# Finer-grained start and end of the combine phase: first pair load, last projection, final adds and output stores

A Trainium2 kernel in raw Bass, reviewed for correctness before it was run.

## The reference

~~~python
import numpy as np
import jax
import jax.numpy as jnp
def _softmax(x, axis=-1):
    return jax.nn.softmax(x, axis=axis)
def _gelu(x):
    return jax.nn.gelu(x, approximate=True)
def _silu(x):
    return jax.nn.silu(x)
def _sigmoid(x):
    return jax.nn.sigmoid(x)
def _layernorm(x, axis=-1, eps=1e-05):
    m = jnp.mean(x, axis=axis, keepdims=True)
    v = jnp.var(x, axis=axis, keepdims=True)
    return (x - m) / jnp.sqrt(v + eps)
def _scatter_add(tgt, idx, src, axis=0):
    return tgt.at[idx].add(src)
def _segment_sum(src, seg, n):
    return jax.ops.segment_sum(src, seg, n)
kernel_name = 'mk_adaln_ffn_d1_seqx_r4_ca6032'
def setup_inputs(seed: int=0):
    np.random.seed(seed)
    _w = jnp.asarray
    def _rec_inputs():
        import jax
        import jax.numpy as jnp
        _rk = jax.random.key(seed)
        x = -0.0003929 + 0.9999 * jax.random.normal(jax.random.fold_in(_rk, 1), (8, 512, 256), jnp.float32)
        _lenS = 512 - jax.random.randint(jax.random.fold_in(_rk, 7), (8,), 0, max(1, 512 // 4) + 1, jnp.int32)
        _lenS2 = 512 - jax.random.randint(jax.random.fold_in(_rk, 8), (8,), 0, max(1, 512 // 4) + 1, jnp.int32)
        cond_256 = -0.0209273 + 1.04763 * jax.random.normal(jax.random.fold_in(_rk, 11), (8, 64), jnp.float32)
        return (x, cond_256)
    x, cond_256 = _rec_inputs()
    def _L0_cond_setup():
        import jax, jax.numpy as jnp
        import numpy as np
        EPS = 1e-08
        def hamilton(q1, q2):
            w1, x1, y1, z1 = (q1[..., i, :] for i in range(4))
            w2, x2, y2, z2 = (q2[..., i, :] for i in range(4))
            w = w1 * w2 - x1 * x2 - y1 * y2 - z1 * z2
            x = w1 * x2 + x1 * w2 + y1 * z2 - z1 * y2
            y = w1 * y2 - x1 * z2 + y1 * w2 + z1 * x2
            z = w1 * z2 + x1 * y2 - y1 * x2 + z1 * w2
            return jnp.stack([w, x, y, z], axis=-2)
        def _normalize(q):
            return q / jnp.sqrt(jnp.sum(q * q, axis=0, keepdims=True) + EPS)
        key = jax.random.key(seed)
        k1, k2, k3, k4 = jax.random.split(key, 4)
        B, T, d_model = (4, 1024, 256)
        quat_dim = d_model // 4
        x = jax.random.normal(k1, (B, T, d_model), dtype=jnp.float32)
        q_left = jax.random.normal(k2, (4, quat_dim), dtype=jnp.float32)
        q_right = jax.random.normal(k3, (4, quat_dim), dtype=jnp.float32)
        spectral_gate = jax.random.uniform(k4, (1, 1, 1, quat_dim), dtype=jnp.float32)
        return {'x': x, 'q_left': q_left, 'q_right': q_right, 'spectral_gate': spectral_gate}
    _L0_cond_all = _L0_cond_setup()
    _L0_cond_in = {k: v for k, v in _L0_cond_all.items() if k in ('q_right', 'spectral_gate')}
    del _L0_cond_all
    def _L0_ffn_setup():
        import jax, jax.numpy as jnp
        import numpy as np
        D_IN, D_H, D_OUT = (256, 256, 256)
        D_MOE = 1024
        N_EXPERTS = 8
        TOP_K = 2
        key = jax.random.key(seed)
        ks = jax.random.split(key, 10)
        s = lambda d: 1.0 / np.sqrt(d)
        x = jax.random.normal(ks[0], (2, 512, D_IN), dtype=jnp.float32)
        W_in = jax.random.normal(ks[1], (D_IN, D_H), dtype=jnp.float32) * s(D_IN)
        b_in = jnp.zeros((D_H,), jnp.float32)
        W_gate = jax.random.normal(ks[2], (D_H, N_EXPERTS), dtype=jnp.float32) * s(D_H)
        b_gate = jnp.zeros((N_EXPERTS,), jnp.float32)
        W1 = jax.random.normal(ks[3], (N_EXPERTS, D_H, D_MOE), dtype=jnp.float32) * s(D_H)
        b1 = jnp.zeros((N_EXPERTS, D_MOE), jnp.float32)
        W2 = jax.random.normal(ks[4], (N_EXPERTS, D_MOE, D_H), dtype=jnp.float32) * s(D_MOE)
        b2 = jnp.zeros((N_EXPERTS, D_H), jnp.float32)
        W_out = jax.random.normal(ks[5], (D_H, D_OUT), dtype=jnp.float32) * s(D_H)
        b_out = jnp.zeros((D_OUT,), jnp.float32)
        return {'x': x, 'W_in': W_in, 'b_in': b_in, 'W_gate': W_gate, 'b_gate': b_gate, 'W1': W1, 'b1': b1, 'W2': W2, 'b2': b2, 'W_out': W_out, 'b_out': b_out}
    _L0_ffn_all = _L0_ffn_setup()
    _L0_ffn_in = {k: v for k, v in _L0_ffn_all.items() if k in ('W_in', 'b_in', 'W_gate', 'b_gate', 'W1', 'b1', 'W2', 'b2', 'W_out', 'b_out')}
    del _L0_ffn_all
    return {'x': x, 'cond_256': cond_256, 'L0_cond_q_right': _L0_cond_in['q_right'], 'L0_cond_spectral_gate': _L0_cond_in['spectral_gate'], 'L0_ffn_W_in': _L0_ffn_in['W_in'], 'L0_ffn_b_in': _L0_ffn_in['b_in'], 'L0_ffn_W_gate': _L0_ffn_in['W_gate'], 'L0_ffn_b_gate': _L0_ffn_in['b_gate'], 'L0_ffn_W1': _L0_ffn_in['W1'], 'L0_ffn_b1': _L0_ffn_in['b1'], 'L0_ffn_W2': _L0_ffn_in['W2'], 'L0_ffn_b2': _L0_ffn_in['b2'], 'L0_ffn_W_out': _L0_ffn_in['W_out'], 'L0_ffn_b_out': _L0_ffn_in['b_out']}
def reference(x, cond_256, L0_cond_q_right, L0_cond_spectral_gate, L0_ffn_W_in, L0_ffn_b_in, L0_ffn_W_gate, L0_ffn_b_gate, L0_ffn_W1, L0_ffn_b1, L0_ffn_W2, L0_ffn_b2, L0_ffn_W_out, L0_ffn_b_out):
    import jax
    import jax.numpy as jnp
    def _L0_cond_ref(x, q_left, q_right, spectral_gate):
        import jax, jax.numpy as jnp
        import numpy as np
        EPS = 1e-08
        def hamilton(q1, q2):
            w1, x1, y1, z1 = (q1[..., i, :] for i in range(4))
            w2, x2, y2, z2 = (q2[..., i, :] for i in range(4))
            w = w1 * w2 - x1 * x2 - y1 * y2 - z1 * z2
            x = w1 * x2 + x1 * w2 + y1 * z2 - z1 * y2
            y = w1 * y2 - x1 * z2 + y1 * w2 + z1 * x2
            z = w1 * z2 + x1 * y2 - y1 * x2 + z1 * w2
            return jnp.stack([w, x, y, z], axis=-2)
        def _normalize(q):
            return q / jnp.sqrt(jnp.sum(q * q, axis=0, keepdims=True) + EPS)
        B, T, d_model = x.shape
        quat_dim = d_model // 4
        x_quat = x.reshape(B, T, 4, quat_dim)
        x_spectral = jnp.fft.fft(x_quat, axis=1)
        x_filtered = jnp.fft.ifft(x_spectral * spectral_gate, axis=1).real.astype(x.dtype)
        q_left_n = _normalize(q_left)
        q_right_n = _normalize(q_right)
        conj_sign = jnp.array([1.0, -1.0, -1.0, -1.0], dtype=x.dtype)[:, None]
        q_right_conj = q_right_n * conj_sign
        x_right = hamilton(x_filtered, q_right_conj)
        x_rotated = hamilton(q_left_n, x_right)
        return x_rotated.reshape(B, T, d_model)
    def _L0_ffn_ref(x, W_in, b_in, W_gate, b_gate, W1, b1, W2, b2, W_out, b_out):
        import jax, jax.numpy as jnp
        import numpy as np
        D_IN, D_H, D_OUT = (256, 256, 256)
        D_MOE = 1024
        N_EXPERTS = 8
        TOP_K = 2
        B, S, _ = x.shape
        h = x @ W_in + b_in
        t = h.reshape(B * S, -1)
        logits = t @ W_gate + b_gate
        probs = jax.nn.softmax(logits, axis=-1)
        topv, topi = jax.lax.top_k(probs, TOP_K)
        topv = topv / jnp.sum(topv, axis=-1, keepdims=True)
        route = jnp.zeros_like(probs).at[jnp.arange(t.shape[0])[:, None], topi].set(topv)
        mid = jax.nn.relu(jnp.einsum('nd,edh->neh', t, W1) + b1)
        eout = jnp.einsum('neh,ehd->ned', mid, W2) + b2
        moe_out = jnp.einsum('ne,ned->nd', route, eout)
        out = moe_out.reshape(B, S, -1) @ W_out + b_out
        return out
    x = x + _L0_ffn_ref(_L0_cond_ref(x, cond_256, L0_cond_q_right, L0_cond_spectral_gate), L0_ffn_W_in, L0_ffn_b_in, L0_ffn_W_gate, L0_ffn_b_gate, L0_ffn_W1, L0_ffn_b1, L0_ffn_W2, L0_ffn_b2, L0_ffn_W_out, L0_ffn_b_out)
    return x
_drawn_inputs = setup_inputs
def setup_inputs(seed=0):
    import zlib
    import numpy as np
    out = dict(_drawn_inputs(seed))
    spreads = {'L0_ffn_b_in': (0.0, 0.1),
     'L0_ffn_b_gate': (0.0, 0.1),
     'L0_ffn_b1': (0.0, 0.1),
     'L0_ffn_b2': (0.0, 0.1),
     'L0_ffn_b_out': (0.0, 0.1)}
    factors = {}
    for name, (base, spread) in spreads.items():
        noise = np.random.default_rng([zlib.crc32(name.encode()), seed]).standard_normal(out[name].shape)
        drawn = base * np.exp(spread * noise) if base else spread * noise
        out[name] = jnp.asarray(drawn.astype(out[name].dtype))
    for name, factor in factors.items():
        out[name] = (out[name] * factor).astype(out[name].dtype)
    return out
~~~

## The kernel before

This version passed the check below.

Parts that the change does not touch are left out, as marked.

~~~python
import concourse.bass as bass
from concourse import mybir
from contextlib import ExitStack
def moe_program(nc, x, cond, q_right, gate, W_in, b_in, W_gate, b_gate, W1, b1, W2, b2, W_out, b_out, out):
    f32, f16, bf16, i32 = mybir.dt.float32, mybir.dt.float16, mybir.dt.bfloat16, mybir.dt.int32
    ALU, ACT, AX = mybir.AluOpType, mybir.ActivationFunctionType, mybir.AxisListType
    P = 128
    N, D = x.shape
    E, _, F = W1.shape
    KD, KF = D // P, F // P
    NT = N // P
    K = 2
    TS = 256
    H = TS // P
    NTILE = (K * N + E * (TS - 1)) // TS
    NA = NTILE * H
    CH = D // 4
    NCOND = cond.shape[0]
    XG = 4
    NG = NT // XG
    NP = NT // 2
    LG = 2
    LQ4 = 4
    LT = NT // LG
    zbuf = nc.dram_tensor("z_by_token", (N, 2 * D), f16, kind="Internal").ap()
    ybuf = nc.dram_tensor("y_by_choice", (K * N + NTILE * TS, D), f32, kind="Internal").ap()
    ctx = ExitStack()
    with ctx:
        def sb(name, shape, dt):
            return ctx.enter_context(nc.sbuf_tensor(name, shape, dt))
        def sem(name):
            return ctx.enter_context(nc.semaphore(name))
        bank = [ctx.enter_context(nc.psum_tensor(f"bank{i}", [P, 512], f32)) for i in range(8)]
        FB = [bank[i] for i in (0, 1, 6, 7)]
        XB = [bank[i] for i in (2, 3)]
        YB = [bank[i] for i in (4, 5)]
        LB = [bank[i] for i in (6, 7)]
        LASTB = [bank[i] for i in (4, 3)]
        TB = [bank[i] for i in (2, 3)]
        ZB = [bank[i] for i in (0, 1, 4, 5)]
        w1s = sb("w1s", [P, E, 2, KD, F], f16)
        w2s = sb("w2s", [P, E, 2, KF, D], f16)
        ident = sb("ident", [P, P], f32)
        ident16 = sb("ident16", [P, P], f16)
        ones = sb("ones", [P, P], f32)
        ones16 = sb("ones16", [P, P], f16)
        ones3 = sb("ones3", [3, P], bf16)
        before = sb("before", [P, P], f16)
        mask = sb("mask", [P, CH], f32)
        iota_row = sb("iota_row", [P, P], f32)
        iota_e = sb("iota_e", [P, E], f32)
        t16 = sb("t16", [P, NT], f16)
        iota16 = sb("iota16", [P, P, 2], f16)
        widx = sb("widx", [P, K, 2], f32)
        dhalf = sb("dhalf", [P, 2 * K, NA], f32)
        dsum = sb("dsum", [P, NA], f32)
        pad_row = sb("pad_row", [P, NA], f32)
        scan_keep = sb("scan_keep", [P, E, NT], f32)
        qsrc = sb("qsrc", [P, 4 + NCOND + 1], f32)
        wgr = sb("wgr", [P, KD, E], f32)
        brow = sb("brow", [E * KF + KD, P], f32)
        bgr = sb("bgr", [1, E], f32)
        b2b = sb("b2b", [P, E, D], f32)
        boutb = sb("boutb", [P, D], f32)
        wout = sb("wout", [P, KD, D], f32)
        sgn = sb("sgn", [P, 6, 4], f32)
        lq = sb("lq", [P, 2, 4], f32)
        rq = sb("rq", [P, 4, 4], f32)
        coef = sb("coef", [P, 2, 4], f32)
        ctmp = sb("ctmp", [P, 2, 4, 4], f32)
        nrm = sb("nrm", [P, 8, 2], f32)
        qsq = sb("qsq", [P, 16], f32)
        wg = sb("wg", [P, KD, P // LQ4], f32)
# ... lines 74 to 93 left out
        TE = NT * E
# ... lines 95 to 144 left out
        RAW = KD * F
# ... lines 146 to 151 left out
        RG = (3 * KF + 2 * KD) * TS
        gx = region[:, RG:RG + 2 * H * D].bitcast(f16).rearrange("p (s h d) -> p s h d", s=2, h=H)
        ysb = region[:, RG + 2 * H * D:RG + 4 * H * D].rearrange("p (s h d) -> p s h d", s=2, h=H)
        RR = RG + 4 * H * D
# ... lines 156 to 160 left out
        CT = 2
        NS = NT // CT
        SF = CT * K * D
        fin1 = w1s[:, 1:E].bitcast(f32).rearrange("p e l k f -> p (e l k f)")
        fin2 = w2s[:, 1:E].bitcast(f32).rearrange("p e l k f -> p (e l k f)")
        NF1 = (E - 1) * KD * F // SF
        def pairs(i):
            at = fin1[:, i * SF:(i + 1) * SF] if i < NF1 else fin2[:, (i - NF1) * SF:(i - NF1 + 1) * SF]
            return at.rearrange("p (t k d) -> p t k d", t=CT, k=K)
        ztok, y1r = (fin2[:, (NS - NF1 + i) * SF:(NS - NF1 + i + 1) * SF].rearrange(
            "p (s t d) -> p s t d", s=2, t=CT) for i in range(2))
        zt = fin2[:, (NS - NF1 + 2) * SF:(NS - NF1 + 3) * SF].rearrange("p (s t k c) -> p s t k c", s=2, t=CT, k=KD)
        XC = NT // 4
        xres = [region[:, RR:RR + XC * D], region[:, RR + XC * D:RR + 2 * XC * D],
                w1s[:, 0].bitcast(f32).rearrange("p l k f -> p (l k f)"),
                w2s[:, 0].bitcast(f32).rearrange("p l k f -> p (l k f)")]
        def residual(i):
            c, q = divmod(i, XC // CT)
            return xres[c][:, q * CT * D:(q + 1) * CT * D].rearrange("p (t d) -> p t d", t=CT)
        s_q, s_win, s_small, s_late = sem("q_loaded"), sem("win_loaded"), sem("small_loaded"), sem("late_loaded")
        s_gt = sem("gate_loaded")
# ... lines 182 to 206 left out
        s_exp = sem("exp_ready")
        s_m = sem("choices_ready")
        s_rank = sem("ranks_product")
        s_ord = sem("expert_order_ready")
        s_oh = sem("column_onehots_ready")
        s_ohu = sem("row_onehots_ready")
        s_ohp = sem("onehots_multiplied")
        s_te = sem("tile_ranks_ready")
        s_idx = sem("slot_map_ready")
        s_zn = sem("z_norm_ready")
        s_zt1, s_zt2 = sem("z_norm_transposed"), sem("z_norm_top_ready")
        s_zm = sem("z_norm_max_product")
        s_sq1, s_sq2 = sem("w1_squared"), sem("w2_squared")
        s_sp, s_s = sem("norms_summed"), sem("powers_ready")
        s_wh, s_wl = sem("weights_high"), sem("weights_low")
        s_bsq = sem("b1_squared")
        s_xmx, s_xm1 = sem("x_max_ready"), sem("x_max_transposed")
        s_xm2, s_xm3 = sem("x_top_ready"), sem("x_top_spread")
        s_wsq = sem("weff_squared")
        s_sx = sem("z_scale_ready")
        s_zlo = sem("z_split")
        s_ho = sem("exponents_ready")
        s_tab = sem("tables_ready")
        s_g = [sem(f"rows_gathered{i}") for i in range(2)]
        s_xd = [sem(f"rows_turned{i}") for i in range(2)]
        s_f = [sem(f"first_rows_gathered{i}") for i in range(H)]
        s_r0p = sem("first_rows_transposed")
        s_r0h, s_r0l = sem("first_rows_high"), sem("first_rows_low")
        s_mp = sem("mid_product")
        s_mf = sem("mid_relu")
        s_mh, s_mq = sem("mid_high"), sem("mid_split")
        s_yp, s_ys = sem("y_product"), sem("y_ready")
        s_sc = [sem(f"rows_scattered{i}") for i in range(2)]
        s_yi = [sem(f"pairs_loaded{i}") for i in range(NS)]
        s_y1 = sem("first_choice_scaled")
        s_z = sem("choices_mixed")
        s_zp = sem("mix_transposed")
        s_zt = sem("mix_copied")
        s_op = sem("out_product")
        s_xb = sem("x_plus_bias")
        s_o = sem("out_ready")
        s_xf = [sem(f"residual_loaded{i}") for i in range(4)]
        s_st = sem("out_stored")
        block = ctx.enter_context(nc.Block())
        x_t = x.rearrange("(t p) d -> p t d", p=P)
        out_t = out.rearrange("(t p) d -> p t d", p=P)
        z_t = zbuf.rearrange("(t p) d -> p t d", p=P)
        y_t = ybuf[0:K * N, :].rearrange("(t p k) d -> p t k d", p=P, k=K)
        def quarter(j, i):
            if i < 2:
                return raw1[:, i, :], w1s[:, j, 0, i, :], w1s[:, j, 1, i, :], s12[:, j, 0:1].bitcast(f32)
            k = slice((i - 2) * KF // 2, (i - 1) * KF // 2)
            return tuple(a.rearrange("p k d -> p (k d)") for a in (raw2[:, k], w2s[:, j, 0, k], w2s[:, j, 1, k])
                         ) + (s12[:, j, 1:2].bitcast(f32),)
        def later(i, n):
            return not isinstance(i, int) or i >= n
        GT = NT * P * K // TS // E
        def tiles(eng, step):
            for a in range(GT):
                step(a, a % 2, 0, a)
            with eng.Fori(1, E - 1) as g:
                for t in range(GT):
                    step(g * GT + t, t % 2, g, t)
            for a in range((E - 1) * GT, NTILE):
                step(a, a % 2, a // GT, a % GT)
        def combine(step):
            for i in range(NS):
                step(i, i % 2)
        XB0 = 30
        def load_channels(eng, half):
            rows = slice(half * CH, (half + 1) * CH)
            with nc.allow_non_contiguous_dma(reason="a few hundred words, one per channel"):
                eng.dma_start(qsrc[rows, 4:4 + NCOND], cond.rearrange("c q -> q c")).then_inc(s_q, 16)
                eng.dma_start(qsrc[rows, 0:4], q_right.rearrange("c q -> q c")).then_inc(s_q, 16)
                eng.dma_start(qsrc[rows, 4 + NCOND:5 + NCOND], gate.rearrange("c q -> q c")).then_inc(s_gt, 16)
        @block.sync
        def _(sp):
# ... lines 284 to 289 left out
            sp.dma_start(bgr[:], b_gate.rearrange("(a e) -> a e", a=1)).then_inc(s_small, 16)
            sp.dma_start(wout[:], W_out.rearrange("(k p) n -> p k n", p=P)).then_inc(s_late, 16)
            sp.dma_start(boutb[:], b_out.partition_broadcast(P)).then_inc(s_late, 16)
            def load_w1(j):
# ... lines 294 to 310 left out
                                 ).then_inc(s_xd[a % 2], 16)
            def load_residual():
                sp.wait_ge(s_wl, 4 * E)
                sp.wait_ge(s_yp, N // TS + 1)
                for c in range(4):
                    sp.dma_start(xres[c].rearrange("p (t d) -> p t d", t=XC), x_t[:, c * XC:(c + 1) * XC, :]
                                 ).then_inc(s_xf[c], 16)
            def store_z(i):
                sp.wait_ge(s_zlo, i + 1)
                sp.dma_start(z_t[:, 2 * i:2 * i + 2, :], zst[:, i % 4].rearrange("p t l d -> p t (l d)")
                             ).then_inc(s_zst[i % 4], 16)
            for i in range(2):
                store_z(i)
            sp.wait_ge(s_ord, 1)
            load_w1(0)
            load_w2(0)
            for i in range(2, NP):
                store_z(i)
            sp.wait_ge(s_f[H - 1], 16)
            load_w1(1)
            turn(1)
            load_w2(1)
            for a in range(NTILE):
                if a + 2 < NTILE:
                    turn(a + 2)
                j = a // GT + 2
                if a % GT == 1 and j < E:
                    load_w1(j)
                if a % GT == 2 and j < E:
                    load_w2(j)
                if a == XB0 - 3:
                    load_residual()
            sp.wait_ge(s_sc[0], 16 * H * ((NTILE + 1) // 2))
            sp.wait_ge(s_sc[1], 16 * H * (NTILE // 2))
            for i in range(NS):
                sp.dma_start(pairs(i), y_t[:, i * CT:(i + 1) * CT]).then_inc(s_yi[i], 16)
            sp.wait_ge(s_st, 16 * NS)
        @block.gpsimd
        def _(pool):
            chain = [0]
            def link(ins):
                chain[0] += 1
                ins.then_inc(s_pc, 1)
                pool.wait_ge(s_pc, chain[0])
            g = nc.gpsimd
            link(g.memset(ident[:], 0.0))
            g.affine_select(out=ident[:], in_=ident[:], compare_op=ALU.not_equal, fill=1.0, base=0,
                            pattern=[[-1, P]], channel_multiplier=1).then_inc(s_id, 1)
            pool.wait_ge(s_id, 1)
            link(g.memset(mask[:], 0.0))
            link(g.affine_select(out=mask[:], in_=mask[:], compare_op=ALU.not_equal, fill=1.0, base=0,
                                 pattern=[[-1, CH]], channel_multiplier=1))
            g.affine_select(out=mask[:], in_=mask[:], compare_op=ALU.not_equal, fill=1.0, base=-CH,
                            pattern=[[-1, CH]], channel_multiplier=1).then_inc(s_mask, 1)
            link(g.memset(before[:], -1.0))
            link(g.affine_select(out=before[:], in_=before[:], compare_op=ALU.is_ge, fill=0.0, base=0,
                                 pattern=[[-1, P]], channel_multiplier=1))
            g.tensor_copy(ident16[:], ident[:])
            g.memset(ones[:], 1.0)
            g.memset(ones16[:], 1.0)
            g.memset(ones3[:], 1.0)
            g.memset(wg[:], 0.0)
            g.iota(iota_row[:], [[1, P]], base=0, channel_multiplier=0, allow_small_or_imprecise_dtypes=True)
            g.iota(iota_e[:], [[1, E]], base=-E, channel_multiplier=0, allow_small_or_imprecise_dtypes=True)
            g.iota(t16[:], [[0, 2], [P, NT // 2]], base=1, channel_multiplier=1, allow_small_or_imprecise_dtypes=True)
            g.iota(iota16[:], [[1, P], [0, 2]], base=0, channel_multiplier=0, allow_small_or_imprecise_dtypes=True)
            g.iota(widx[:], [[1, K], [K * N // 2, 2]], base=0, channel_multiplier=0,
                   allow_small_or_imprecise_dtypes=True)
            g.iota(pad_row[:], [[P, NA]], base=K * N + 2, channel_multiplier=1,
                   allow_small_or_imprecise_dtypes=True)
            link(g.memset(scan_keep[:], 1.0))
# ... lines 382 to 408 left out
                g.tensor_tensor(b1p[:, j, :], bT[:, 0:E * KF].rearrange("p (e c) -> p e c", e=E)[
                    :, bass.ds(e, 1), :].rearrange("p e c -> p (e c)"),
                    cbits[:, 2, 1, j:j + 1].bitcast(f32).to_broadcast([P, KF]), ALU.mult).then_inc(s_tab, 1)
            def gather(a):
                for h in range(H):
                    at = src[:, 1, a * H + h:a * H + h + 1]
                    g.indirect_dma_start(out=gx[:, a % 2, h, :], out_offset=None, in_=zbuf,
                                         in_offset=bass.IndirectOffsetOnAxis(ap=at, axis=0)
                                         ).then_inc(s_g[a % 2] if a else s_f[h], 16)
            def scatter(a):
                for h in range(H):
                    pool.wait_ge(s_ys, a + 1 + h * (a == NTILE - 1))
                    at = dst[:, a * H + h:a * H + h + 1]
                    g.indirect_dma_start(out=ybuf, out_offset=bass.IndirectOffsetOnAxis(ap=at, axis=0),
                                         in_=ysb[:, a % 2, h, :], in_offset=None).then_inc(s_sc[a % 2], 16)
            pool.wait_ge(s_idx, 1)
            for q in range(4):
                pool.wait_ge(s_zst[q], 16 * (NT // 8))
            gather(0)
            gather(1)
            pool.wait_ge(s_ho, 1)
            table(0)
            for a in range(NTILE):
                if a + 2 < NTILE:
                    if a == 0:
                        pool.wait_ge(s_r0p, 1)
                    else:
                        pool.wait_ge(s_xd[a % 2], 16 * H * ((a + 1) // 2))
                    gather(a + 2)
                if a % GT == 2 and a // GT + 1 < E:
                    table(a // GT + 1)
                if a:
                    scatter(a - 1)
            scatter(NTILE - 1)
            for i in range(NS):
                pool.wait_ge(s_o, i + 1)
                pool.dma_start(out_t[:, i * CT:(i + 1) * CT, :], residual(i)).then_inc(s_st, 16)
        @block.scalar
        def _(act):
            s = nc.scalar
            load_channels(act, 1)
            for g in range(NG):
                act.dma_start(xin[:, g * XG:(g + 1) * XG], x_t[:, g * XG:(g + 1) * XG, :]).then_inc(s_x[g], 16)
            act.wait_ge(s_n2, 1)
            s.activation(nrm[:, 1, :], nrm[:, 0, :], ACT.Sqrt).then_inc(s_root, 1)
            def copy_xt(i):
                act.wait_ge(s_xtp, i + 1)
                s.activation(xt_sb[:, i].rearrange("p t k c -> p (t k c)"), TB[i % 2][:], ACT.Copy
                             ).then_inc(s_xt, 1)
            def exp(g):
                act.wait_ge(s_ml, g + 1)
                t = slice(g * LT, (g + 1) * LT)
                s.activation(ex[:, t], dl[:, t], ACT.Exp).then_inc(s_exp, 1)
            def z_out(i):
                act.wait_ge(s_zpr, i + 1)
                if i >= 4:
                    act.wait_ge(s_zst[i % 4], 16 * (i // 4))
                s.activation(zst[:, i % 4, :, 0, :], ZB[i % 4][:].rearrange("p (t d) -> p t d", t=2), ACT.Copy,
                             scale=sx[:, 0:1].bitcast(f32)).then_inc(s_zc, 1)
            def z_squares(i):
                act.wait_ge(s_zc, i + 1)
                if i:
                    act.wait_ge(s_zsq, i)
                s.activation(zj[:].rearrange("p (t d) -> p t d", t=2), zst[:, i % 4, :, 0, :], ACT.Square,
                             accum_out=zss[:, i:i + 1]).then_inc(s_zsq, 1)
            def w1_squares(j):
                act.wait_ge(s_w1, 16 * (j + 1))
                s.activation(w1s[:, j, 0].rearrange("p k f -> p (k f)"), raw1.rearrange("p k f -> p (k f)"),
                             ACT.Square, accum_out=wss[:, 0:1]).then_inc(s_sq1, 1)
            def w2_squares(j):
                act.wait_ge(s_w2, 32 * (j + 1))
                s.activation(w2s[:, j, 0].rearrange("p k f -> p (k f)"), raw2.rearrange("p k f -> p (k f)"),
                             ACT.Square, accum_out=wss[:, 1:2]).then_inc(s_sq2, 1)
            def piece(j, i):
                act.wait_ge(s_s, j + 1)
                raw, high, _, scale = quarter(j, i)
                s.activation(high, raw, ACT.Copy, scale=scale).then_inc(s_wh, 1)
            def copy_logits(g):
                act.wait_ge(s_lgp, g + 1)
                s.activation(lgt[:, g], LB[g][:], ACT.Copy).then_inc(s_lgc, 1)
            for i in range(NP // 2):
                copy_xt(i)
            copy_logits(0)
            for i in range(NP // 2, NP):
# ... lines 493 to 495 left out
                if i == 9:
                    act.wait_ge(s_we, 1)
                    s.activation(zj[:], weff.rearrange("p k d -> p (k d)"), ACT.Square,
                                 accum_out=bss[:, E + 1:E + 2]).then_inc(s_wsq, 1)
            copy_logits(1)
            act.wait_ge(s_sx, 1)
            act.wait_ge(s_wsq, 1)
            z_out(0)
            exp(1)
# ... lines 505 to 512 left out
            for i in range(4):
                piece(0, i)
            act.wait_ge(s_te, 1)
            act.wait_ge(s_ho, 1)
            act.wait_ge(s_r0p, 1)
            s.activation(xsr[:, 0, 0:KD].rearrange("p m t -> p (m t)"), XB[0][:].bitcast(f16)[:, 0:KD * TS], ACT.Copy
                         ).then_inc(s_r0h, 1)
            def tile(a, par, j):
                r = act.value_load(tile_e[0:1, a:a + 1], min_val=0, max_val=E - 1)
                if a % GT == 0 and j < E:
                    act.wait_ge(s_tab, j + 1)
                for b in range(4):
                    act.wait_ge(s_mp, a * 4 + (b + 1))
                    if a:
                        act.wait_ge(s_mq, a * 4 + (b - 3))
                    for c in range(2):
                        f = 2 * b + c
                        m = s.activation(midf[:, b, c * TS:(c + 1) * TS], FB[b][:, c * TS:(c + 1) * TS], ACT.Relu,
                                         bias=b1p[:, bass.ds(r, 1), f:f + 1].rearrange("p e c -> p (e c)"),
                                         scale=cbits[:, 0, 1, bass.ds(r, 1)].bitcast(f32))
                    m.then_inc(s_mf, 1)
                if j + 1 < E:
                    if a % GT == 0:
                        w1_squares(j + 1)
                        w2_squares(j + 1)
                    if 0 < a % GT < 3:
                        for i in range(2):
                            piece(j + 1, 2 * (a % GT - 1) + i)
            for a in range(NTILE):
                tile(a, a % 2, a // GT)
            def copy_mix(i, par):
                act.wait_ge(s_zp, i + 1)
                if i >= 2:
                    act.wait_ge(s_op, i - 1)
                s.activation(zt[:, par].rearrange("p t k c -> p (t k c)"), bank[par][:], ACT.Copy).then_inc(s_zt, 1)
            def scale_first(i, par):
                act.wait_ge(s_yi[i], 16)
                if i >= 2:
                    act.wait_ge(s_z, (i - 1) * CT)
                for t in range(CT):
                    s.activation(y1r[:, par, t, :], pairs(i)[:, t, 0, :], ACT.Copy,
                                 scale=route[:, 0, i * CT + t:i * CT + t + 1]).then_inc(s_y1, 1)
                if i >= 1:
                    copy_mix(i - 1, 1 - par)
            combine(scale_first)
            copy_mix(NS - 1, (NS - 1) % 2)
        @block.vector
        def _(dve):
            v = nc.vector
            chain = [0]
            def link(ins):
                chain[0] += 1
                ins.then_inc(s_dc, 1)
                dve.wait_ge(s_dc, chain[0])
            def bc(ap, shape):
                return ap.to_broadcast(shape)
            link(v.memset(sgn[:], 1.0))
            flat = sgn[:].rearrange("p r m -> p (r m)")
            for at, n in ((1, 3), (7, 1), (9, 1), (14, 1)):
                v.memset(flat[:, at:at + n], -1.0)
            for rows, at, n in ((slice(0, CH), 17, 3), (slice(0, CH), 23, 1), (slice(CH, P), 18, 1),
                                (slice(CH, P), 21, 1)):
                last = v.memset(flat[rows, at:at + n], -1.0)
            link(last)
            dve.wait_ge(s_q, 16 * 4)
            def row(first, rows, r):
                t = qsrc[rows, first:first + 4].rearrange("p (c d) -> p c d", d=2)
                return t[:, ::(-1 if r & 2 else 1), ::(-1 if r & 1 else 1)]
            for half in range(2):
                rows = slice(half * CH, (half + 1) * CH)
                for k in range(2):
                    v.tensor_copy(lq[rows, k, :].rearrange("p (c d) -> p c d", d=2), row(4, rows, 2 * k + half))
            for j in range(4):
                last = v.tensor_copy(rq[:, j, :].rearrange("p (c d) -> p c d", d=2), row(0, slice(0, P), j))
            last.then_inc(s_lr, 1)
# ... lines 588 to 743 left out
            NB = NT // 2
# ... lines 745 to 824 left out
            def add_bias(i):
                c, q = divmod(i, NS // 4)
                if q == 0:
                    dve.wait_ge(s_xf[c], 16)
                v.tensor_tensor(residual(i), residual(i), bc(boutb[:].unsqueeze(1), [P, CT, D]), ALU.add
                                ).then_inc(s_xb, 1)
            dve.wait_ge(s_te, 1)
            dve.wait_ge(s_r0p, 1)
            v.tensor_copy(xsr[:, 0, KD:2 * KD].rearrange("p m t -> p (m t)"), XB[1][:].bitcast(f16)[:, 0:KD * TS]
                          ).then_inc(s_r0l, 1)
            dve.wait_ge(s_tab, 1)
            dve.wait_ge(s_late, 16 * 2)
            for a in range(NTILE):
                tile(a, a % 2, a // GT)
                for i in range(2 * (a - XB0), 2 * (a - XB0) + 2):
                    if 0 <= i < NS:
                        add_bias(i)
            r = dve.value_load(tile_e[0:1, NTILE - 1:NTILE], min_val=0, max_val=E - 1)
            dve.wait_ge(s_sc[0], NTILE // 2 * (16 * H))
            for h in range(H):
                dve.wait_ge(s_yp, NTILE + h)
                v.scalar_tensor_tensor(ysb[:, 0, h, :], LASTB[h][:, 0:D],
                                       cbits[:, 1, 1, bass.ds(r, 1)].bitcast(f32),
                                       b2b[:, bass.ds(r, 1), :].rearrange("p e d -> p (e d)"), ALU.mult, ALU.add
                                       ).then_inc(s_ys, 1)
            def finish(i, par):
                dve.wait_ge(s_op, i + 1)
                dve.wait_ge(s_xb, i + 1)
                v.tensor_tensor(residual(i), bank[2 + par][:].rearrange("p (t d) -> p t d", t=CT), residual(i),
                                ALU.add).then_inc(s_o, 1)
            def mix(i, par):
                if i >= 2:
                    dve.wait_ge(s_zp, i - 1)
                for t in range(CT):
                    dve.wait_ge(s_y1, i * CT + t + 1)
                    v.scalar_tensor_tensor(ztok[:, par, t, :], pairs(i)[:, t, 1, :],
                                                  route[:, 1, i * CT + t:i * CT + t + 1], y1r[:, par, t, :],
                                                  ALU.mult, ALU.add).then_inc(s_z, 1)
                if i >= 2:
                    finish(i - 2, par)
            combine(mix)
            finish(NS - 2, 0)
            finish(NS - 1, 1)
        @block.tensor
        def _(pe):
            mm, tr = nc.tensor.matmul, nc.tensor.transpose
            NR = E * KF + KD
            pe.wait_ge(s_id, 1)
            def x_pair(i):
                g = 2 * i // XG
                pe.wait_ge(s_x[g], 16)
                if i >= 2:
                    pe.wait_ge(s_xt, i - 1)
                for t in range(2):
                    for k in range(KD):
                        last = tr(TB[i % 2][:, (t * KD + k) * P:(t * KD + k + 1) * P],
                                  xin[:, 2 * i + t, k * P:(k + 1) * P], ident[:])
                last.then_inc(s_xtp, 1)
            def logits_half(g):
                pe.wait_ge(s_xt, (g + 1) * NP // 2)
                for k in range(KD):
                    for q in range(LQ4):
                        t = g * LT + q * (LT // LQ4)
                        last = mm(LB[g][q * (P // LQ4):(q + 1) * (P // LQ4), :], wg[:, k, :],
                                  xt_t[:, t:t + LT // LQ4, k, :], start=(k == 0), stop=(k == KD - 1))
                last.then_inc(s_lgp, 1)
            def logits_t(g):
                pe.wait_ge(s_lgc, g + 1)
                for b in range(LT // LQ4):
                    last = tr(LB[g][:, b * P:(b + 1) * P], lgt[:, g, b * P:(b + 1) * P], ident[:])
                last.then_inc(s_lgt, 1)
            def z_pair(i):
                if i >= 4:
                    pe.wait_ge(s_zlo, i - 3)
                if i == 3:
                    pe.wait_ge(s_sx, 1)
                mm(ZB[i % 4][:], ones3[:], bin3[:], start=True, stop=False, skip_group_check=True)
                for t in range(2):
                    for k in range(KD):
                        last = mm(ZB[i % 4][:, t * D:(t + 1) * D], xt_sb[:, i, t, k, :], weff[:, k, :],
                                  start=False, stop=(k == KD - 1), skip_group_check=True)
                last.then_inc(s_zpr, 1)
            def rows_of_slots(k):
                pe.wait_ge(s_ohu, k + 1)
                pe.wait_ge(s_oh, k + 1)
                for t in range(NT):
                    half, i = divmod(t, NT // 2)
                    m = 2 * k + half
                    last = mm(bank[7][:, m * NA:(m + 1) * NA], ohb[:, k, t // 2, :, t % 2],
                              oha[:, k, t // 2, :, t % 2], start=(i == 0), stop=(i == NT // 2 - 1))
                last.then_inc(s_ohp, 1)
# ... lines 916 to 921 left out
            for ki in range(KD):
                for kj in range(KD):
                    mm(bank[1][:, ki * D:(ki + 1) * D], rt[:, kj, ki * P:(ki + 1) * P], winr[:, kj, :],
                       start=(kj == 0), stop=(kj == KD - 1))
            for kd in range(KD):
                for kj in range(KD):
                    last = mm(bank[6][:, kd * D:(kd + 1) * D], winr[:, kj, kd * P:(kd + 1) * P], rt[:, kj, :],
                              start=(kj == 0), stop=(kj == KD - 1))
            last.then_inc(s_wep, 1)
# ... lines 931 to 934 left out
            for ki in range(KD):
                for kd in range(KD):
                    mm(bank[7][:, 128 + ki * E:128 + (ki + 1) * E], wefft[:, kd, ki * P:(ki + 1) * P], wgr[:, kd, :],
                       start=(kd == 0), stop=(kd == KD - 1))
            pe.wait_ge(s_rep, 1)
            for kd in range(KD):
                mm(bank[7][:, 192:192 + E], binrep[:, kd, :], wgr[:, kd, :], start=(kd == 0), stop=False)
            mm(bank[7][:, 192:192 + E], ones[0:1, :], bgr[:], start=False, stop=True).then_inc(s_wgp, 1)
            for i in range(5, 8):
                x_pair(i)
            def norms(j, at):
                pe.wait_ge(s_sq1, j + 1)
                pe.wait_ge(s_sq2, j + 1)
                mm(at, ones[:], wss[:], start=True, stop=True).then_inc(s_sp, 1)
            pe.wait_ge(s_wg, 1)
            pe.wait_ge(s_b3, 1)
# ... lines 951 to 963 left out
            pe.wait_ge(s_wsq, 1)
            mm(bank[5][:, 256:256 + E + 2], ones[:], bss[:], start=True, stop=True)
            mm(bank[5][:, 192:193], ones[0:1, :], xtop[:], start=True, stop=True).then_inc(s_xm3, 1)
            for i in range(1, NP):
                z_pair(i)
                if i == 2:
                    pe.wait_ge(s_m, LG)
                    m_et = m16[:].rearrange("p e t -> p (e t)")
                    mm(TB[0][:, 0:E * NT], before[:], m_et, start=True, stop=True)
                    mm(TB[0][:, E * NT:2 * E * NT], ones16[:], m_et, start=True, stop=True).then_inc(s_rank, 1)
                if i == 11:
                    rows_of_slots(0)
# ... lines 976 to 981 left out
            pe.wait_ge(s_zt2, 1)
            mm(LB[0][:, 0:1], ones[0:1, :], ztop[:], start=True, stop=True).then_inc(s_zm, 1)
            def w1_at(e, l, k, c):
                return w1s[:, bass.ds(e, 1), l, k, c * P:(c + 1) * P].rearrange("p e f -> p (e f)")
            def w2_at(e, l, c):
                return w2s[:, bass.ds(e, 1), l, c, :].rearrange("p e f -> p (e f)")
            def first_layer(a, par, e, count, rank=None):
# ... lines 989 to 993 left out
                for b in range(4):
                    if later(a, 1):
                        pe.wait_ge(s_mf, a * 4 + (b - 3))
                    for c in range(2):
                        o = FB[b][:, c * TS:(c + 1) * TS]
                        for k in range(KD):
                            w = w1_at(e, 0, k, 2 * b + c)
                            mm(o, w, xs[:, par, 0, k, :], start=(k == 0), stop=False)
                            mm(o, w, xs[:, par, 1, k, :], start=False, stop=False)
                            last = mm(o, w1_at(e, 1, k, 2 * b + c), xs[:, par, 0, k, :], start=False,
                                      stop=(k == KD - 1))
                    last.then_inc(s_mp, 1)
                    if b == 1 and rank is not None:
                        norms(rank, XB[0][:, 0:2])
            def last_rows(e):
                pe.wait_ge(s_ys, NTILE - 2)
                pe.wait_ge(s_mq, NTILE * 4)
                for h in range(H):
                    for f in range(KF):
                        b, c = divmod(f, 2)
                        for l, w in ((0, 0), (1, 0), (0, 1)):
                            last = mm(LASTB[h][:, 0:D],
                                      mids[:, 0, l, b, c * TS + h * P:c * TS + (h + 1) * P], w2_at(e, w, f),
                                      start=(f == 0 and l == 0 and w == 0), stop=(f == KF - 1 and w == 1))
                    last.then_inc(s_yp, 1)
            def second_layer(a, par, e):
                if later(a, 2):
                    pe.wait_ge(s_ys, a - 1)
                for b in range(4):
                    pe.wait_ge(s_mq, a * 4 + (b + 1))
                    for c in range(2):
                        f = 2 * b + c
                        for l, w in ((0, 0), (1, 0), (0, 1)):
                            for h in range(H):
                                last = mm(YB[par][:, h * D:(h + 1) * D],
                                          mids[:, par, l, b, c * TS + h * P:c * TS + (h + 1) * P], w2_at(e, w, f),
                                          start=(f == 0 and l == 0 and w == 0 and h == 0),
# ... lines 1031 to 1042 left out
                    if t == 2 and split:
                        pe.wait_ge(s_s, g + 2)
                    second_layer(a - 1, 1 - par, last)
            pe.wait_ge(s_ho, 1)
            for h in range(H):
                pe.wait_ge(s_f[h], 16)
                for m in range(2 * KD):
                    at = m % KD * TS + h * P
                    last = tr(XB[m // KD][:].bitcast(f16)[:, at:at + P], gx[:, 0, h, m * P:(m + 1) * P], ident16[:])
            last.then_inc(s_r0p, 1)
            pe.wait_ge(s_te, 1)
            tiles(pe, tile)
            last_rows(expert(NTILE - 1))
            def project(i, par):
                pe.wait_ge(s_zt, i + 1)
                if i >= 2:
                    pe.wait_ge(s_o, i - 1)
                for t in range(CT):
                    for k in range(KD):
                        last = mm(bank[2 + par][:, t * D:(t + 1) * D], zt[:, par, t, k, :], wout[:, k, :],
                                  start=(k == 0), stop=(k == KD - 1))
                last.then_inc(s_op, 1)
            def mix_t(i, par):
                if i >= 2:
                    pe.wait_ge(s_zt, i - 1)
                for t in range(CT):
                    pe.wait_ge(s_z, i * CT + t + 1)
                    for k in range(KD):
                        last = tr(bank[par][:, (t * KD + k) * P:(t * KD + k + 1) * P],
                                  ztok[:, par, t, k * P:(k + 1) * P], ident[:])
                last.then_inc(s_zp, 1)
                if i >= 1:
                    project(i - 1, 1 - par)
            combine(mix_t)
            project(NS - 1, (NS - 1) % 2)
_ARGS = ['x', 'cond_256', 'L0_cond_q_right', 'L0_cond_spectral_gate', 'L0_ffn_W_in', 'L0_ffn_b_in', 'L0_ffn_W_gate',
         'L0_ffn_b_gate', 'L0_ffn_W1', 'L0_ffn_b1', 'L0_ffn_W2', 'L0_ffn_b2', 'L0_ffn_W_out', 'L0_ffn_b_out']
def kernel(**inputs):
    import numpy as _np
    import concourse.bacc as _bacc
    from concourse import mybir as _mybir
    from concourse.bass_utils import run_bass_kernel_spmd as _run
    nc = _bacc.Bacc("TRN2", target_bir_lowering=False, num_devices=1)
    arrays, args = {}, []
    for name in _ARGS:
        a = _np.ascontiguousarray(inputs[name])
        if name == 'x':
            a = a.reshape(-1, a.shape[-1])
        if name == 'L0_cond_spectral_gate':
            a = a.reshape(1, -1)
        arrays[f"in_{name}"] = a
        args.append(nc.dram_tensor(f"in_{name}", a.shape, _mybir.dt.from_np(a.dtype), kind="ExternalInput").ap())
    shape = _np.shape(inputs['x'])
    out = nc.dram_tensor("out_0", (shape[0] * shape[1], shape[2]), _mybir.dt.float32, kind="ExternalOutput").ap()
    moe_program(nc, *args, out)
    r = _run(nc, [arrays], core_ids=[0])
    return r.results[0]["out_0"].reshape(shape)
~~~

## The change

The combine phase reads each token's two expert rows, mixes them, projects the mix through `W_out`, adds the residual and stores the result. The change shortens both ends of that pipeline. The first pair load is split per token tile so that scaling can begin after half of it. The last projection is split over two PSUM banks so that add and store follow each token tile. The final two groups are stored from the SP queue instead of the GpSimd queue.

~~~diff
--- before.py
+++ after.py
@@ -35,8 +35,9 @@
         XB = [bank[i] for i in (2, 3)]
         YB = [bank[i] for i in (4, 5)]
         LB = [bank[i] for i in (6, 7)]
         LASTB = [bank[i] for i in (4, 3)]
+        ENDB = [bank[i] for i in (3, 4)]
         TB = [bank[i] for i in (2, 3)]
         ZB = [bank[i] for i in (0, 1, 4, 5)]
         w1s = sb("w1s", [P, E, 2, KD, F], f16)
         w2s = sb("w2s", [P, E, 2, KF, D], f16)
@@ -237,17 +238,18 @@
         s_mh, s_mq = sem("mid_high"), sem("mid_split")
         s_yp, s_ys = sem("y_product"), sem("y_ready")
         s_sc = [sem(f"rows_scattered{i}") for i in range(2)]
         s_yi = [sem(f"pairs_loaded{i}") for i in range(NS)]
+        s_y0 = [sem(f"first_pairs_loaded{t}") for t in range(CT)]
         s_y1 = sem("first_choice_scaled")
         s_z = sem("choices_mixed")
         s_zp = sem("mix_transposed")
         s_zt = sem("mix_copied")
         s_op = sem("out_product")
         s_xb = sem("x_plus_bias")
         s_o = sem("out_ready")
         s_xf = [sem(f"residual_loaded{i}") for i in range(4)]
-        s_st = sem("out_stored")
+        s_st, s_st2 = sem("out_stored"), sem("last_out_stored")
         block = ctx.enter_context(nc.Block())
         x_t = x.rearrange("(t p) d -> p t d", p=P)
         out_t = out.rearrange("(t p) d -> p t d", p=P)
         z_t = zbuf.rearrange("(t p) d -> p t d", p=P)
@@ -341,11 +343,20 @@
                 if a == XB0 - 3:
                     load_residual()
             sp.wait_ge(s_sc[0], 16 * H * ((NTILE + 1) // 2))
             sp.wait_ge(s_sc[1], 16 * H * (NTILE // 2))
-            for i in range(NS):
+            for t in range(CT):
+                sp.dma_start(pairs(0)[:, t:t + 1], y_t[:, t:t + 1]).then_inc(s_y0[t], 16)
+            for i in range(1, NS):
                 sp.dma_start(pairs(i), y_t[:, i * CT:(i + 1) * CT]).then_inc(s_yi[i], 16)
-            sp.wait_ge(s_st, 16 * NS)
+            sp.wait_ge(s_o, NS - 1)
+            sp.dma_start(out_t[:, (NS - 2) * CT:(NS - 1) * CT, :], residual(NS - 2)).then_inc(s_st2, 16)
+            for t in range(CT):
+                sp.wait_ge(s_o, NS + t)
+                sp.dma_start(out_t[:, (NS - 1) * CT + t:(NS - 1) * CT + t + 1, :], residual(NS - 1)[:, t:t + 1]
+                             ).then_inc(s_st2, 16)
+            sp.wait_ge(s_st2, 16 * 3)
+            sp.wait_ge(s_st, 16 * (NS - 2))
         @block.gpsimd
         def _(pool):
             chain = [0]
             def link(ins):
@@ -439,9 +450,9 @@
                     table(a // GT + 1)
                 if a:
                     scatter(a - 1)
             scatter(NTILE - 1)
-            for i in range(NS):
+            for i in range(NS - 2):
                 pool.wait_ge(s_o, i + 1)
                 pool.dma_start(out_t[:, i * CT:(i + 1) * CT, :], residual(i)).then_inc(s_st, 16)
         @block.scalar
         def _(act):
@@ -545,12 +556,15 @@
                 if i >= 2:
                     act.wait_ge(s_op, i - 1)
                 s.activation(zt[:, par].rearrange("p t k c -> p (t k c)"), bank[par][:], ACT.Copy).then_inc(s_zt, 1)
             def scale_first(i, par):
-                act.wait_ge(s_yi[i], 16)
+                if i:
+                    act.wait_ge(s_yi[i], 16)
                 if i >= 2:
                     act.wait_ge(s_z, (i - 1) * CT)
                 for t in range(CT):
+                    if i == 0:
+                        act.wait_ge(s_y0[t], 16)
                     s.activation(y1r[:, par, t, :], pairs(i)[:, t, 0, :], ACT.Copy,
                                  scale=route[:, 0, i * CT + t:i * CT + t + 1]).then_inc(s_y1, 1)
                 if i >= 1:
                     copy_mix(i - 1, 1 - par)
@@ -863,9 +877,13 @@
                 if i >= 2:
                     finish(i - 2, par)
             combine(mix)
             finish(NS - 2, 0)
-            finish(NS - 1, 1)
+            dve.wait_ge(s_xb, NS)
+            for t in range(CT):
+                dve.wait_ge(s_op, NS + t)
+                v.tensor_tensor(residual(NS - 1)[:, t], ENDB[t][:, 0:D], residual(NS - 1)[:, t], ALU.add
+                                ).then_inc(s_o, 1)
         @block.tensor
         def _(pe):
             mm, tr = nc.tensor.matmul, nc.tensor.transpose
             NR = E * KF + KD
@@ -1073,9 +1091,15 @@
                 last.then_inc(s_zp, 1)
                 if i >= 1:
                     project(i - 1, 1 - par)
             combine(mix_t)
-            project(NS - 1, (NS - 1) % 2)
+            pe.wait_ge(s_zt, NS)
+            pe.wait_ge(s_o, NS - 2)
+            for t in range(CT):
+                for k in range(KD):
+                    last = mm(ENDB[t][:, 0:D], zt[:, (NS - 1) % 2, t, k, :], wout[:, k, :], start=(k == 0),
+                              stop=(k == KD - 1))
+                last.then_inc(s_op, 1)
 _ARGS = ['x', 'cond_256', 'L0_cond_q_right', 'L0_cond_spectral_gate', 'L0_ffn_W_in', 'L0_ffn_b_in', 'L0_ffn_W_gate',
          'L0_ffn_b_gate', 'L0_ffn_W1', 'L0_ffn_b1', 'L0_ffn_W2', 'L0_ffn_b2', 'L0_ffn_W_out', 'L0_ffn_b_out']
 def kernel(**inputs):
     import numpy as _np
~~~

## The check

The check is the build for the chip, then a run in the instruction-level simulator with its race detector on. The run must end, and the outputs must be finite and agree with the reference within bounds. The ways it can end:

A. it passes
B. a data race: two accesses to the same memory (SBUF, PSUM or DRAM) that nothing orders, a PSUM bank conflict among them
C. a semaphore race: a wait that different increments can meet, or an increment or clear that is not ordered with a wait and can change what the wait sees
D. deadlock or hang: instructions wait on each other for ever, whether the build finds the cycle, the simulator stops, or the run times out
E. NaN or inf turns up in an output or on the way
F. wrong values: finite, but they differ from the reference by more than the check allows
G. a read of memory that was never written or still holds another tile's data, or an access out of bounds
H. the build refuses the kernel: no space, an operand or instruction that the hardware rules do not allow, or a check of the builder such as low-precision accumulation
I. the chip stops the program with an error

## The review, before the run

Sizes: N=4096, NT=32, CT=2, NS=16, NTILE=39, D=256. Pairs 0..13 lie in `fin1`. Pairs 14 and 15, `ztok`, `y1r` and `zt` lie in `fin2`.

**PSUM banks of the last projection (least trusted place).** `ENDB` is bank 3, then bank 4.
- Bank 3 was last written by `project(13, 1)` and read by `finish(13)`, which raises `s_o` to 14. `pe.wait_ge(s_o, NS - 2)` waits for exactly 14.
- Bank 4 is new to this phase. Its last user was `LASTB[0]`, written in `last_rows` and read by the vector engine with an increment of `s_ys`.
- That read is ordered before the new write. The scatter waits on `s_ys`, SP waits on both `s_sc`, and the pair loads follow. The chain then runs through ACT, `s_y1`, the mix, `s_z`, the transposes and `s_zt` to PE.
- The earlier accumulation in bank 4 was closed by `stop`, and the new one begins with `start=(k == 0)`.
- While PE writes bank 4 for t=1, the vector engine may read bank 3 (t=0) or bank 2 (`finish(14)`). ACT only touches banks 0 and 1. No bank is shared.

**`s_op`.** Projections 0..14 give 15, and the split one gives 16 and 17. `finish(14)` waits for 15, and the new adds wait for `NS + t` = 16, 17. `copy_mix` needs at most 14. All increments come from PE in order.

**`s_o`.** `finish` 0..14 gives 15, and the split adds give 16 and 17. GpSimd waits for 1..14 and stores groups 0..13. SP waits for 15 and stores group 14, then for 16 and 17 and stores the halves of group 15. Each wait covers the add whose data is stored.

**Store completion.** `s_st` receives 14×16 and SP waits for `16 * (NS - 2)` = 224. `s_st2` receives 3×16 and SP waits for 48. Both waits are for full totals, so no partial DMA count can satisfy them. The output slices 28:30, 30:31 and 31:32 complete the range without overlap.

**First pair load.** Each half has its own semaphore, and ACT waits for `s_y0[t]` before scaling tile t. The vector engine reads `pairs(0)[:, t, 1, :]` after `s_y1` reaches t+1, which follows the same wait. `s_yi[0]` is neither raised nor awaited any more, because ACT skips it with `if i:`. Both DMA sides are [128, 1, 2, 256]. The SP waits on both `s_sc` still precede these loads, so reuse of the weight area is ordered as before.

**`zt` half 1.** `copy_mix(15)` waits for `s_op` 14, so `project(13)` has finished with it. PE waits for `s_zt` 16 before reading it.

**Residual 15.** `dve.wait_ge(s_xb, NS)` covers all sixteen bias adds, which run at a=30..37. While SP stores columns of t=0, the vector engine writes only columns of t=1.

**Deadlock.** SP issues all pair loads before it blocks on `s_o`, and nothing in the pipeline needs SP afterwards. `finish(13)` needs `project(13)`, issued in `mix_t(14)`. `finish(14)` needs `project(14)`, issued in `mix_t(15)`. PE's final wait for `s_o` 14 depends on no later PE work.

**Shapes and rules.** The add takes [128, 256] operands with one PSUM input, which respects the Trainium skill's PSUM page (at most one PSUM tensor input per vector instruction). The DMA runs have a contiguous last dimension and no cast, so the HWDGE queue suits them. Three extra semaphores should fit: the visible ones number about eighty, plus those in the omitted declarations.

**Numerics.** The sums have the same order and the same dtypes, only another bank.

No suspicion stays open. What remains is the omitted code, such as a hidden use of a changed semaphore.

A 95%, B 1.5%, C 1%, D 0.8%, E 0.2%, F 0.5%, G 0.3%, H 0.6%, I 0.1%

Forecast: A

## The result

The version passed the check. It also gave the right result on a Trainium2 chip.

## An earlier try

An earlier version of this change failed with a semaphore race:

~~~text
SemaphoreRace: SP (I-552) increments semaphore 220:out_stored from 224 to 240 and is not ordered after Pool (I-15658)'s wait for it >= 224, which can be met by Pool (I-1486) (incremented it to 16), Pool (I-1488) (incremented it to 32), Pool (I-1490) (incremented it to 48), Pool (I-1492) (incremented it to 64), Pool (I-1494) (incremented it to 80), Pool (I-1496) (incremented it to 96), Pool (I-1498) (incremented it to 112), Pool (I-1500) (incremented it to 128), Pool (I-1502) (incremented it to 144), Pool (I-1504) (incremented it to 160), Pool (I-1506) (incremented it to 176), Pool (I-1508) (incremented it to 192), Pool (I-1510) (incremented it to 208), Pool (I-1512) (incremented it to 224) and also by Pool (I-1488) (incremented it to 32), Pool (I-1490) (incremented it to 48), Pool (I-1492) (incremented it to 64), Pool (I-1494) (incremented it to 80), Pool (I-1496) (incremented it to 96), Pool (I-1498) (incremented it to 112), Pool (I-1500) (incremented it to 128), Pool (I-1502) (incremented it to 144), Pool (I-1504) (incremented it to 160), Pool (I-1506) (incremented it to 176), Pool (I-1508) (incremented it to 192), Pool (I-1510) (incremented it to 208), Pool (I-1512) (incremented it to 224) and this update: on hardware the wait may pass after either.
~~~

From that version to this one:

~~~diff
--- before.py
+++ after.py
@@ -242,19 +242,19 @@
         s_y0 = [sem(f"first_pairs_loaded{t}") for t in range(CT)]
         s_y1 = sem("first_choice_scaled")
         s_z = sem("choices_mixed")
         s_zp = sem("mix_transposed")
         s_zt = sem("mix_copied")
         s_op = sem("out_product")
         s_xb = sem("x_plus_bias")
         s_o = sem("out_ready")
         s_xf = [sem(f"residual_loaded{i}") for i in range(4)]
-        s_st = sem("out_stored")
+        s_st, s_st2 = sem("out_stored"), sem("last_out_stored")
         block = ctx.enter_context(nc.Block())
         x_t = x.rearrange("(t p) d -> p t d", p=P)
         out_t = out.rearrange("(t p) d -> p t d", p=P)
         z_t = zbuf.rearrange("(t p) d -> p t d", p=P)
         y_t = ybuf[0:K * N, :].rearrange("(t p k) d -> p t k d", p=P, k=K)
         def quarter(j, i):
             if i < 2:
                 return raw1[:, i, :], w1s[:, j, 0, i, :], w1s[:, j, 1, i, :], s12[:, j, 0:1].bitcast(f32)
             k = slice((i - 2) * KF // 2, (i - 1) * KF // 2)
@@ -343,24 +343,25 @@
                 if a == XB0 - 3:
                     load_residual()
             sp.wait_ge(s_sc[0], 16 * H * ((NTILE + 1) // 2))
             sp.wait_ge(s_sc[1], 16 * H * (NTILE // 2))
             for t in range(CT):
                 sp.dma_start(pairs(0)[:, t:t + 1], y_t[:, t:t + 1]).then_inc(s_y0[t], 16)
             for i in range(1, NS):
                 sp.dma_start(pairs(i), y_t[:, i * CT:(i + 1) * CT]).then_inc(s_yi[i], 16)
             sp.wait_ge(s_o, NS - 1)
-            sp.dma_start(out_t[:, (NS - 2) * CT:(NS - 1) * CT, :], residual(NS - 2)).then_inc(s_st, 16)
+            sp.dma_start(out_t[:, (NS - 2) * CT:(NS - 1) * CT, :], residual(NS - 2)).then_inc(s_st2, 16)
             for t in range(CT):
                 sp.wait_ge(s_o, NS + t)
                 sp.dma_start(out_t[:, (NS - 1) * CT + t:(NS - 1) * CT + t + 1, :], residual(NS - 1)[:, t:t + 1]
-                             ).then_inc(s_st, 16)
-            sp.wait_ge(s_st, 16 * (NS + 1))
+                             ).then_inc(s_st2, 16)
+            sp.wait_ge(s_st2, 16 * 3)
+            sp.wait_ge(s_st, 16 * (NS - 2))
         @block.gpsimd
         def _(pool):
             chain = [0]
             def link(ins):
                 chain[0] += 1
                 ins.then_inc(s_pc, 1)
                 pool.wait_ge(s_pc, chain[0])
             g = nc.gpsimd
             link(g.memset(ident[:], 0.0))
~~~

## Which parts matter

Each of these was run through the same check:

- the change without its part at lines 345 to 347 (from `for i in range(NS):`) of the kernel before: deadlocked ("DeadlockException: Deadlock detected! / simulate(): machine quiescent with 46 timeline(s) still parked — deadlock: /   core 0 I-1479: parked on SemWait { wait: SyncWait { sync_type: semaphore, id: 215, ant_name: Some("out_ready"), wait_mode: sem_ge_imm, wait_value: Some(1), wait_reg: None }, receive_overhead_ns: 8 }")
- the change without its part at lines 867 to 1077 (from `finish(NS - 1, 1)`) of the kernel before: deadlocked ("DeadlockException: Deadlock detected! / simulate(): machine quiescent with 5 timeline(s) still parked — deadlock: /   core 0 I-15650: parked on SemWait { wait: SyncWait { sync_type: semaphore, id: 97, ant_name: Some("barrier_Pool_Activation_PE_DVE_SP_release"), wait_mode: sem_ge_imm, wait_value: Some(1), wait_reg: None }, receive_overhead_ns: 4 }")

## Why

**Store counters (the earlier try decides).** The earlier try raised `s_st` from both queues. Pool's fourteen stores took it to 224, and SP's stores took it on to 240 and beyond. The detector then found a wait by Pool (I-15658) for 224 that Pool's own fourteen increments could meet, but that SP's increment could help to meet too.

No Pool line printed waits on `s_st`. The number I-15658 lies far above the stores (I-1486 to I-1512) and close to the I-15650 that is parked on the closing barrier in another run. The wait was therefore probably added at the end of the program; what adds it is not shown.

Now `s_st` has one raiser, Pool, with 14 × 16 = 224. `s_st2` has one raiser, SP, with 3 × 16 = 48. Each wait asks for the full total of one queue. This split is the only difference between the two versions, so it decides.

**First pair load.** ACT skips `s_yi[0]` for i = 0 and waits for `s_y0[t]`, which SP raises once per half. Without the SP part, SP raises `s_yi[0]` and nothing raises `s_y0`. ACT's first `act.wait_ge(s_y0[t], 16)` then has no holder that could come. No `s_y1`, `s_z`, `s_op` or `s_o` follows, which fits the reported wait for `out_ready` at 1. In that run SP's old wait for `16 * NS` = 256 on `s_st` could not have been met either, since Pool stores only fourteen groups.

**Counts of `s_op` and `s_o`.** Projections 0 to 14 give 15, and the two bank-wise products give 16 and 17. The adds wait for `NS + t` and raise `s_o` to 16 and 17, which SP awaits in the same order. Without the DVE and PE parts, `finish(NS - 1, 1)` raises `s_o` only to 16. SP's wait for 17 then has no holder, and the run stopped with an instruction parked on the closing barrier. The printed message does not show SP's wait for 17; the count does.

**PSUM banks.** Bank 3 last held `project(13)`, read by `finish(13)`, which raises `s_o` to 14. `pe.wait_ge(s_o, NS - 2)` waits for exactly that. Bank 2 still belongs to `project(14)` and `finish(14)`, which is why `ENDB` takes bank 4 and not bank 2. With bank 2 there, PE's wait for 14 would not cover `finish(14)`, and write and read would be unordered (not run).

Bank 4's last reader is the vector engine's `LASTB[0]` step. It raises `s_ys`, the last scatters wait on that, SP waits on both `s_sc`, and the pair loads, scaling, mixing and transposes lead back to PE through `s_zt`. Dropping `pe.wait_ge(s_o, NS - 2)` would leave bank 3 unordered against `finish(13)` (not run).

**Residual.** `dve.wait_ge(s_xb, NS)` covers all sixteen bias adds. The two final adds write separate columns, so SP may store t = 0 while t = 1 is added.

**Not settled.** No run removed a bank choice or a PSUM wait alone: the run without the DVE and PE parts took the bank choice out together with the counts and stopped on the counts. Those arguments therefore rest on the code and the clean detector run. Whether the change saves time is not shown.

## On a chip

The version also gave the right result on a Trainium2 chip, as the result states. The Trainium skill's PSUM page says that two engines on one bank and quadrant at once raise an error and may return wrong data, and one good chip run does not cover every timing; against that stand the waits in the code and the race detector's clean pass.

## The review in hindsight

The forecast was right. The step that decided it was the count of store completions on two semaphores: `s_st` receives 14×16, `s_st2` receives 3×16. That is the place where the earlier try failed. The review gave the most doubt to the PSUM banks and did not say why two store semaphores are needed. Its closing remark, "a hidden use of a changed semaphore", comes near the Pool wait that caught the earlier try.

One argument was loose. It judged semaphore space by "the visible ones number about eighty, plus those in the omitted declarations", without knowing how many were omitted or where the numbering starts. The tool texts give `out_ready` number 215 and `out_stored` number 220, so the names reach past 220 of the 256 semaphores that the Trainium skill's overview gives. They fit, but the count of visible names did not show it.

## What to carry to other kernels

When some DMAs of a stream move to another queue, give the new queue its own completion semaphore and wait for each queue's full total. A wait for one queue's share can otherwise be met by increments from the other, even a wait that no printed line of the kernel shows. When one step is split into two, follow the new count through every raiser and waiter: here each half-applied variant that was run ended in a deadlock.
